# Reordered block pipeline of rank_edges: split table queries, earlier row one-hots, and a separate semaphore for the row PSUM banks

A Trainium2 kernel in raw Bass, reviewed for correctness before it was run.

## The reference

~~~python
import numpy as np
import jax
import jax.numpy as jnp
def _softmax(x, axis=-1):
    return jax.nn.softmax(x, axis=axis)
def _gelu(x):
    return jax.nn.gelu(x, approximate=True)
def _silu(x):
    return jax.nn.silu(x)
def _sigmoid(x):
    return jax.nn.sigmoid(x)
def _layernorm(x, axis=-1, eps=1e-05):
    m = jnp.mean(x, axis=axis, keepdims=True)
    v = jnp.var(x, axis=axis, keepdims=True)
    return (x - m) / jnp.sqrt(v + eps)
def _scatter_add(tgt, idx, src, axis=0):
    return tgt.at[idx].add(src)
def _segment_sum(src, seg, n):
    return jax.ops.segment_sum(src, seg, n)
kernel_name = 'mk_gnn_resnorm_d4_gnn_r64_fb22fd'
def setup_inputs(seed: int=0):
    np.random.seed(seed)
    _w = jnp.asarray
    def _rec_inputs():
        import jax
        import jax.numpy as jnp
        _gk = jax.random.key(seed)
        x = -0.0005121 + 1.001 * jax.random.normal(jax.random.fold_in(_gk, 1), (100000, 64), jnp.float32)
        src = jax.random.randint(jax.random.fold_in(_gk, 2), (25000,), 0, 100000, jnp.int32)
        dst = jax.random.randint(jax.random.fold_in(_gk, 3), (25000,), 0, 100000, jnp.int32)
        _o = jnp.argsort(dst, stable=True)
        src = src[_o]
        dst = dst[_o]
        edge_weight = jax.random.uniform(jax.random.fold_in(_gk, 13), (25000,), jnp.float32, 0.0, 0.999999)
        return (x, src, dst, edge_weight)
    x, src, dst, edge_weight = _rec_inputs()
    def _L0_gnn_setup():
        import jax, jax.numpy as jnp
        import numpy as np
        N_NODES = 50000
        N_EDGES = 12500
        IN_CH = 64
        OUT_CH = 64
        NHEAD = 8
        def _edge_softmax(e, dst, num_nodes):
            mx = jax.ops.segment_max(e, dst, num_segments=num_nodes)
            mx = jax.lax.stop_gradient(mx)
            ex = jnp.exp(e - mx[dst])
            s = jax.ops.segment_sum(ex, dst, num_segments=num_nodes)
            return ex / s[dst]
        key = jax.random.key(seed)
        ks = jax.random.split(key, 10)
        ndata = jax.random.normal(ks[0], (N_NODES, IN_CH), dtype=jnp.float32)
        src = jax.random.randint(ks[1], (N_EDGES,), 0, N_NODES)
        dst = jax.random.randint(ks[2], (N_EDGES,), 0, N_NODES)
        sc = 1.0 / np.sqrt(IN_CH)
        W1 = jax.random.normal(ks[3], (IN_CH, OUT_CH), dtype=jnp.float32) * sc
        b1 = jnp.zeros((OUT_CH,), dtype=jnp.float32)
        W2 = jax.random.normal(ks[4], (IN_CH, OUT_CH), dtype=jnp.float32) * sc
        b2 = jnp.zeros((OUT_CH,), dtype=jnp.float32)
        Wres = jax.random.normal(ks[5], (IN_CH, OUT_CH), dtype=jnp.float32) * sc
        bres = jnp.zeros((OUT_CH,), dtype=jnp.float32)
        m = jnp.ones((3, NHEAD, OUT_CH // NHEAD), dtype=jnp.float32)
        return {'ndata': ndata, 'src': src, 'dst': dst, 'W1': W1, 'b1': b1, 'W2': W2, 'b2': b2, 'Wres': Wres, 'bres': bres, 'm': m}
    _L0_gnn_all = _L0_gnn_setup()
    _L0_gnn_in = {k: v for k, v in _L0_gnn_all.items() if k in ('W1', 'b1', 'W2', 'b2', 'Wres', 'bres', 'm')}
    del _L0_gnn_all
    def _L1_gnn_setup():
        import jax, jax.numpy as jnp
        import numpy as np
        N_NODES = 100000
        N_EDGES = 25000
        F_IN = 64
        F_OUT = 64
        K = 6
        key = jax.random.key(seed)
        k1, k2, k3, k4 = jax.random.split(key, 4)
        x = jax.random.normal(k1, (N_NODES, F_IN), dtype=jnp.float32)
        edge_index = jax.random.randint(k2, (2, N_EDGES), 0, N_NODES, dtype=jnp.int64)
        edge_weight = jax.random.uniform(k3, (N_EDGES,), dtype=jnp.float32)
        W = jax.random.normal(k4, (K, F_IN, F_OUT), dtype=jnp.float32) * (1.0 / np.sqrt(F_IN))
        b = jnp.zeros((F_OUT,), dtype=jnp.float32)
        return {'x': x, 'edge_index': edge_index, 'edge_weight': edge_weight, 'W': W, 'b': b}
    _L1_gnn_all = _L1_gnn_setup()
    _L1_gnn_in = {k: v for k, v in _L1_gnn_all.items() if k in ('W', 'b')}
    del _L1_gnn_all
    def _L2_gnn_setup():
        import jax, jax.numpy as jnp
        import numpy as np
        N_NODES = 100000
        N_EDGES = 18750
        D_FEAT = 64
        key = jax.random.key(seed)
        k1, k2, k3 = jax.random.split(key, 3)
        h = jax.random.normal(k1, (N_NODES, D_FEAT), dtype=jnp.float32)
        edge_src = jax.random.randint(k2, (N_EDGES,), 0, N_NODES, dtype=jnp.int32)
        edge_dst = jax.random.randint(k3, (N_EDGES,), 0, N_NODES, dtype=jnp.int32)
        return {'h': h, 'edge_src': edge_src, 'edge_dst': edge_dst}
    _L2_gnn_all = _L2_gnn_setup()
    _L2_gnn_in = {k: v for k, v in _L2_gnn_all.items() if k in ()}
    del _L2_gnn_all
    def _L3_gnn_setup():
        import jax, jax.numpy as jnp
        import numpy as np
        N_NODES = 50000
        N_EDGES = 12500
        D_IN = 64
        D_HID = 128
        D_OUT = 64
        key = jax.random.key(seed)
        k0, k1, k2, k3 = jax.random.split(key, 4)
        x = jax.random.normal(k0, (N_NODES, D_IN), dtype=jnp.float32)
        edge_index = jax.random.randint(k1, (2, N_EDGES), 0, N_NODES, dtype=jnp.int32)
        W1 = jax.random.normal(k2, (2 * D_IN, D_HID), dtype=jnp.float32) * 0.05
        b1 = jnp.zeros((D_HID,), dtype=jnp.float32)
        W2 = jax.random.normal(k3, (D_HID, D_OUT), dtype=jnp.float32) * 0.05
        b2 = jnp.zeros((D_OUT,), dtype=jnp.float32)
        return {'x': x, 'edge_index': edge_index, 'W1': W1, 'b1': b1, 'W2': W2, 'b2': b2}
    _L3_gnn_all = _L3_gnn_setup()
    _L3_gnn_in = {k: v for k, v in _L3_gnn_all.items() if k in ('W1', 'b1', 'W2', 'b2')}
    del _L3_gnn_all
    return {'x': x, 'src': src, 'dst': dst, 'edge_weight': edge_weight, 'L0_gnn_W1': _L0_gnn_in['W1'], 'L0_gnn_b1': _L0_gnn_in['b1'], 'L0_gnn_W2': _L0_gnn_in['W2'], 'L0_gnn_b2': _L0_gnn_in['b2'], 'L0_gnn_Wres': _L0_gnn_in['Wres'], 'L0_gnn_bres': _L0_gnn_in['bres'], 'L0_gnn_m': _L0_gnn_in['m'], 'L1_gnn_W': _L1_gnn_in['W'], 'L1_gnn_b': _L1_gnn_in['b'], 'L3_gnn_W1': _L3_gnn_in['W1'], 'L3_gnn_b1': _L3_gnn_in['b1'], 'L3_gnn_W2': _L3_gnn_in['W2'], 'L3_gnn_b2': _L3_gnn_in['b2']}
def reference(x, src, dst, edge_weight, L0_gnn_W1, L0_gnn_b1, L0_gnn_W2, L0_gnn_b2, L0_gnn_Wres, L0_gnn_bres, L0_gnn_m, L1_gnn_W, L1_gnn_b, L3_gnn_W1, L3_gnn_b1, L3_gnn_W2, L3_gnn_b2):
    import jax
    import jax.numpy as jnp
    def _L0_gnn_ref(ndata, src, dst, W1, b1, W2, b2, Wres, bres, m):
        import jax, jax.numpy as jnp
        import numpy as np
        N_NODES = 50000
        N_EDGES = 12500
        IN_CH = 64
        OUT_CH = 64
        NHEAD = 8
        def _edge_softmax(e, dst, num_nodes):
            mx = jax.ops.segment_max(e, dst, num_segments=num_nodes)
            mx = jax.lax.stop_gradient(mx)
            ex = jnp.exp(e - mx[dst])
            s = jax.ops.segment_sum(ex, dst, num_segments=num_nodes)
            return ex / s[dst]
        N = ndata.shape[0]
        H = NHEAD
        loop = jnp.arange(N, dtype=src.dtype)
        s = jnp.concatenate([src, loop])
        d = jnp.concatenate([dst, loop])
        mn = jnp.min(ndata, axis=-1, keepdims=True)
        mx = jnp.max(ndata, axis=-1, keepdims=True)
        x = (ndata - mn) / (mx - mn + 1e-05)
        l = (x @ W1 + b1).reshape(N, H, -1)
        r = (x @ W2 + b2).reshape(N, H, -1)
        le = jax.nn.sigmoid(l[s] + l[d])
        re = jax.nn.sigmoid(r[s] + r[d])
        le = _edge_softmax(le, d, N)
        re = _edge_softmax(re, d, N)
        ft_r = jax.ops.segment_sum(r[s] * le, d, num_segments=N)
        ft_l = jax.ops.segment_sum(ft_r[s] * re, d, num_segments=N)
        h = (m[0] * ft_l).reshape(N, -1) + (x @ Wres + bres)
        return h
    def _L1_gnn_ref(x, edge_index, edge_weight, W, b):
        import jax, jax.numpy as jnp
        import numpy as np
        N_NODES = 100000
        N_EDGES = 25000
        F_IN = 64
        F_OUT = 64
        K = 6
        n = x.shape[0]
        row, col = (edge_index[0], edge_index[1])
        deg = jax.ops.segment_sum(edge_weight, row, num_segments=n)
        dis = jnp.where(deg > 0, jax.lax.rsqrt(jnp.maximum(deg, 1e-30)), 0.0)
        norm = -dis[row] * edge_weight * dis[col]
        def prop(t):
            return jax.ops.segment_sum(norm[:, None] * t[col], row, num_segments=n)
        Kc = W.shape[0]
        Tx0 = x
        out = Tx0 @ W[0]
        Tx1 = prop(Tx0)
        out = out + Tx1 @ W[1]
        for k in range(2, Kc):
            Tx2 = 2.0 * prop(Tx1) - Tx0
            out = out + Tx2 @ W[k]
            Tx0, Tx1 = (Tx1, Tx2)
        return jax.nn.relu(out + b)
    def _L2_gnn_ref(h, edge_src, edge_dst):
        import jax, jax.numpy as jnp
        import numpy as np
        N_NODES = 100000
        N_EDGES = 18750
        D_FEAT = 64
        n = h.shape[0]
        ones = jnp.ones(edge_src.shape[0], dtype=h.dtype)
        deg_out = jnp.maximum(jax.ops.segment_sum(ones, edge_src, num_segments=n), 1.0)
        deg_in = jnp.maximum(jax.ops.segment_sum(ones, edge_dst, num_segments=n), 1.0)
        inv_sqrt_out = jax.lax.rsqrt(deg_out)
        inv_sqrt_in = jax.lax.rsqrt(deg_in)
        w = inv_sqrt_out[edge_src] * inv_sqrt_in[edge_dst]
        m = h[edge_src] * w[:, None]
        h_out = jax.ops.segment_sum(m, edge_dst, num_segments=n)
        return h_out
    def _L3_gnn_ref(x, edge_index, W1, b1, W2, b2):
        import jax, jax.numpy as jnp
        import numpy as np
        N_NODES = 50000
        N_EDGES = 12500
        D_IN = 64
        D_HID = 128
        D_OUT = 64
        row, col = (edge_index[0], edge_index[1])
        x_row = x[row]
        x_col = x[col]
        h = jnp.concatenate([x_row, x_col - x_row], axis=1)
        h = jax.nn.relu(h @ W1 + b1)
        h = h @ W2 + b2
        out = jax.ops.segment_max(h, row, num_segments=x.shape[0])
        out = jnp.where(jnp.isfinite(out), out, jnp.zeros_like(out))
        return out
    edge_index = jnp.stack([src, dst])
    x = _layernorm(x + _L0_gnn_ref(x, src, dst, L0_gnn_W1, L0_gnn_b1, L0_gnn_W2, L0_gnn_b2, L0_gnn_Wres, L0_gnn_bres, L0_gnn_m), axis=-1)
    x = _layernorm(x + _L1_gnn_ref(x, edge_index, edge_weight, L1_gnn_W, L1_gnn_b), axis=-1)
    x = _layernorm(x + _L2_gnn_ref(x, src, dst), axis=-1)
    x = _layernorm(x + _L3_gnn_ref(x, edge_index, L3_gnn_W1, L3_gnn_b1, L3_gnn_W2, L3_gnn_b2), axis=-1)
    return x
_drawn_inputs = setup_inputs
def setup_inputs(seed=0):
    import zlib
    import numpy as np
    out = dict(_drawn_inputs(seed))
    spreads = {'L0_gnn_b1': (0.0, 0.8),
     'L0_gnn_b2': (0.0, 0.1),
     'L0_gnn_bres': (0.0, 0.1),
     'L0_gnn_m': (1.0, 0.2),
     'L1_gnn_b': (0.0, 0.1),
     'L3_gnn_b1': (0.0, 0.393),
     'L3_gnn_b2': (0.0, 0.1)}
    factors = {'L0_gnn_W1': 8.0}
    for name, (base, spread) in spreads.items():
        noise = np.random.default_rng([zlib.crc32(name.encode()), seed]).standard_normal(out[name].shape)
        drawn = base * np.exp(spread * noise) if base else spread * noise
        out[name] = jnp.asarray(drawn.astype(out[name].dtype))
    for name, factor in factors.items():
        out[name] = (out[name] * factor).astype(out[name].dtype)
    return out
~~~

## The kernel before

This version passed the check below.

Parts that the change does not touch are left out, as marked.

~~~python
import concourse.bass as bass
from concourse import mybir
from contextlib import ExitStack
FP32 = mybir.dt.float32
I32 = mybir.dt.int32
U32 = mybir.dt.uint32
F16 = mybir.dt.float16
BF16 = mybir.dt.bfloat16
ALU = mybir.AluOpType
ACT = mybir.ActivationFunctionType
AX = mybir.AxisListType
P = 128
D = 64
N = 100000
E = 25000
NT = -(-E // P)
SLOTS = NT * P
CT = 7
NCH = NT // CT
NONE = N
LO = 784
BLK = 4
NBLK = NT // BLK
META = 8
class Link:
    def __init__(self, eng, sem):
        self.eng, self.sem, self.base, self.k = eng, sem, 0, 0
    def __call__(self, ins):
        self.k += 1
        ins.then_inc(self.sem, 1)
        self.eng.wait_ge(self.sem, self.base + self.k)
        return ins
    def go(self, ins):
        self.k += 1
        ins.then_inc(self.sem, 1)
# ... lines 36 to 46 left out
def staged(eng, count, stages, links=()):
    lag = max(d for d, _ in stages)
    first = 2 * ((lag + 3) // 2)
    def step(t):
        for d, fn in stages:
            if 0 <= t - d < count:
                fn(t - d, (t - d) // 2, (t - d) % 2)
    for t in range(first - 2):
        step(t)
    before = [ln.base + ln.k for ln in links]
    step(first - 2)
    step(first - 1)
    start = [ln.base + ln.k for ln in links]
    per = [z - a for a, z in zip(before, start)]
# ... lines 61 to 69 left out
    for t in range(count // 2 * 2, count + lag):
        step(t)
def wait(eng, sem, value):
    if isinstance(value, int) and value <= 0:
        return
    eng.wait_ge(sem, value)
def pass_gate(nc, pool, gate, gates, value):
    pool.wait_ge(gates, value)
    nc.gpsimd.tensor_tensor(gate[:, 0:1], gate[:, 1:2], gate[:, 1:2], ALU.add).then_inc(gates, 1)
class Scope(ExitStack):
# ... lines 80 to 83 left out
    def sb(self, name, shape, dt=FP32):
        return self.enter_context(self.nc.sbuf_tensor(self.tag + name, shape, dt))
    def ps(self, name, shape, dt=FP32):
        return self.enter_context(self.nc.psum_tensor(self.tag + name, shape, dt))
    def sem(self, name):
        self.sems.append(self.nc.alloc_semaphore(self.tag + name))
        return self.sems[-1]
    def clear(self):
        if self.sems:
            self.nc.clear_and_free_semaphores(self.sems)
            self.nc.all_engine_barrier()
    def block(self):
        return self.enter_context(self.nc.Block())
def constants(nc, c):
    with Scope(nc, "const_") as s:
# ... lines 99 to 104 left out
        def _(pool):
# ... lines 106 to 108 left out
            for t in (c.ident, c.ones, c.tri, c.rank_mask):
                link(pool.memset(t[:, :], 1.0))
            link(pool.affine_select(out=c.ident[:, :], in_=c.ident[:, :], compare_op=ALU.is_equal, fill=0.0,
                                    base=0, pattern=[[-1, P]], channel_multiplier=1))
            link(pool.affine_select(out=c.tri[:, :], in_=c.tri[:, :], compare_op=ALU.is_gt, fill=0.0,
                                    base=0, pattern=[[1, P]], channel_multiplier=-1))
            own = c.rank_mask[:, (BLK - 1) * P:BLK * P]
            link(pool.affine_select(out=own, in_=own, compare_op=ALU.is_gt, fill=0.0,
                                    base=0, pattern=[[-1, P]], channel_multiplier=1))
            pool.nop().then_inc(made, 1)
        @block.vector
        def _(dve):
            dve.wait_ge(made, 1)
            link = Link(dve, s.sem("dve_linked"))
            link(nc.vector.tensor_copy(c.iota16[:, :], io[:, :]))
            link(nc.vector.tensor_copy(c.iota_part[:, :], pi[:, :]))
            link(nc.vector.tensor_copy(c.ident16[:, :], c.ident[:, :]))
            link(nc.vector.memset(c.ones16[:, :], 1.0))
            link(nc.vector.memset(c.w128_16[:, :], 128.0))
def load_edges(nc, c, src, dst, ew):
    full = E // NT
    rest = E - full * NT
    with Scope(nc, "edges_") as s:
        arrived = s.sem("arrived")
        cleared = s.sem("cleared")
        linked = s.sem("linked")
        hi_i = s.sb("hi_i", [P, NT], I32)
        lo_i = s.sb("lo_i", [P, NT], I32)
        block = s.block()
        @block.sync
        def _(sp):
            sp.wait_ge(cleared, 3)
            for a, t in ((src, c.src), (dst, c.dst), (ew, c.ew)):
                sp.dma_start(t[0:full, :], a[0:full * NT].rearrange("(p t) -> p t", t=NT)).then_inc(arrived, 16)
                sp.dma_start(t[full:full + 1, 0:rest], a[full * NT:E].rearrange("(a t) -> a t", a=1)).then_inc(arrived, 16)
        @block.vector
        def _(dve):
            link = Link(dve, linked)
            nc.vector.memset(c.src[:, :], NONE).then_inc(cleared, 1)
            nc.vector.memset(c.dst[:, :], NONE).then_inc(cleared, 1)
            nc.vector.memset(c.ew[:, :], 0.0).then_inc(cleared, 1)
            dve.wait_ge(cleared, 3)
            dve.wait_ge(arrived, 96)
            for v, key, u, g in ((c.src, c.key_s, c.node_s, c.safe_s), (c.dst, c.key_d, c.node_d, c.safe_d)):
                link(nc.vector.tensor_single_scalar(hi_i[:, :], v[:, :], 127, ALU.bitwise_and))
                link(nc.vector.tensor_single_scalar(lo_i[:, :], v[:, :], 7, ALU.logical_shift_right))
                link(nc.vector.tensor_copy(key[:, :, 0], hi_i[:, :]))
                link(nc.vector.tensor_copy(key[:, :, 1], lo_i[:, :]))
                link(nc.vector.tensor_copy(key[:, :, 2], v[:, :]))
                link(nc.vector.scalar_tensor_tensor(out=u[:, :], in0=key[:, :, 0], scalar=float(LO), in1=key[:, :, 1],
                                                    op0=ALU.mult, op1=ALU.add))
                link(nc.vector.tensor_scalar(g[:, :], key[:, :, 2], float(N - 1), None, ALU.min))
def rank_edges(nc, c, key, rank, count, tag):
    H = 512
    with Scope(nc, tag) as s:
        kc = [s.sb(f"keys{b}", [P, BLK, 3]) for b in range(2)]
        oh_hi = [s.sb(f"onehot_hi{b}", [P, BLK, P], BF16) for b in range(2)]
        oh_lo = [s.sb(f"onehot_lo{b}", [P, BLK, LO], BF16) for b in range(2)]
        oh_hiT = [s.sb(f"onehot_hiT{b}", [P, BLK * P], BF16) for b in range(2)]
        diag_hi = s.sb("diag_hi", [P, BLK, P], F16)
        diag_lo = s.sb("diag_lo", [P, BLK, P], F16)
        tab_h = [s.sb(f"count_high{b}", [P, LO], BF16) for b in range(2)]
        tab_l = [s.sb(f"count_low{b}", [P, LO], BF16) for b in range(2)]
        near = [s.sb(f"near{b}", [P, BLK]) for b in range(2)]
        far = s.sb("far", [P, BLK])
        equal = s.sb("equal", [P, BLK * P])
        picked = s.sb("picked", [P, LO])
        run = s.ps("running", [P, 1024])
        got = [s.ps(f"got{k}", [P, 1024]) for k in range(2)]
        row_hi = s.ps("row_hi", [P, 512])
        row_v = s.ps("row_v", [P, 512])
        keys_in, diags, rows, hots, queried, extracted, counted, high, low, dve_l, cleared = (s.sem(n) for n in (
            "keys_in", "diags", "rows", "hots", "queried", "extracted", "counted", "high", "low", "dve_linked", "cleared"))
        block = s.block()
        @block.scalar
        def _(act):
            def diagonals(n, m, b):
                act.wait_ge(keys_in, n + 1)
                wait(act, rows, n)
                for k in range(BLK):
                    nc.scalar.activation(diag_hi[:, k, :], c.ident16[:, :], ACT.Copy, scale=kc[b][:, k, 0:1])
                    last = nc.scalar.activation(diag_lo[:, k, :], c.ident16[:, :], ACT.Copy, scale=kc[b][:, k, 1:2])
                last.then_inc(diags, 1)
            def high_part(n, m, b):
                act.wait_ge(counted, n + 1)
                wait(act, queried, n * BLK)
                nc.scalar.activation(tab_h[b][:, :], run[:, 0:LO], ACT.Copy).then_inc(high, 1)
            staged(act, NBLK, [(0, diagonals), (2, high_part)])
        @block.tensor
        def _(pe):
            pe.wait_ge(cleared, 1)
            for a, z in ((0, H), (H, LO)):
                nc.tensor.matmul(run[:, a:z], tab_h[1][:, 0:P], tab_h[1][:, a:z], start=True, stop=False,
                                 skip_group_check=True)
            def add_counts(n, m, b):
                pe.wait_ge(hots, n + 1)
                wait(pe, low, n)
                for k in range(BLK):
                    for a, z in ((0, H), (H, LO)):
                        last = nc.tensor.matmul(run[:, a:z], oh_hi[b][:, k, :], oh_lo[b][:, k, a:z], start=False, stop=False,
                                                skip_group_check=True)
                last.then_inc(counted, 1)
            def query(n, m, b):
                for k in range(BLK):
                    wait(pe, extracted, n * BLK + k - 1)
                    hot = oh_hiT[b][:, k * P:(k + 1) * P]
                    for a, z in ((0, H), (H, LO)):
                        nc.tensor.matmul(got[k % 2][:, a:z], hot, tab_h[1 - b][:, a:z], start=True, stop=False)
                        last = nc.tensor.matmul(got[k % 2][:, a:z], hot, tab_l[1 - b][:, a:z], start=False, stop=True)
                    last.then_inc(queried, 1)
            def spread(n, m, b):
                pe.wait_ge(diags, n + 1)
                wait(pe, hots, n)
                hi, lo = (d[:, :, :].rearrange("p a b -> p (a b)") for d in (diag_hi, diag_lo))
                nc.tensor.matmul(row_hi[:, :], c.ones16[:, :], hi, start=True, stop=True)
                nc.tensor.matmul(row_v[:, :], c.ones16[:, :], hi, start=True, stop=False)
                nc.tensor.matmul(row_v[:, :], c.w128_16[:, :], lo, start=False, stop=True).then_inc(rows, 1)
            staged(pe, NBLK, [(2, add_counts), (2, query), (0, spread)])
        @block.vector
        def _(dve):
            v = nc.vector
            link = Link(dve, dve_l)
            for b in range(2):
                link(v.memset(tab_l[b][:, :], 0.0))
                link(v.memset(tab_h[b][:, :], 0.0))
            v.memset(picked[:, :], 0.0).then_inc(cleared, 1)
            dve.wait_ge(cleared, 1)
            def take_keys(n, m, b):
                wait(dve, diags, n - 1)
                v.tensor_scalar(kc[b][:, :, :].rearrange("p a b -> p (a b)"),
                                key[:, :, :].rearrange("p a b -> p (a b)")[:, bass.ds(n * (3 * BLK), 3 * BLK)],
                                1.0, None, ALU.mult).then_inc(keys_in, 1)
                dve.wait_ge(keys_in, n + 1)
            def hot_hi(n, m, b):
                wait(dve, counted, n - 1)
                link.go(v.tensor_tensor(oh_hi[b][:, :, :], c.iota16[:, 0:P].unsqueeze(1).to_broadcast([P, BLK, P]),
                                        kc[b][:, :, 0:1].to_broadcast([P, BLK, P]), ALU.is_equal))
            def hot_lo(k):
                return lambda n, m, b: link.go(v.tensor_scalar(oh_lo[b][:, k, :], c.iota16[:, :], kc[b][:, k, 1:2], None,
                                                               ALU.is_equal))
            def hot_rows(n, m, b):
                dve.wait_ge(rows, n + 1)
                link.go(v.tensor_scalar(oh_hiT[b][:, :], row_hi[:, :], c.iota_part[:, :], None, ALU.is_equal))
                for k in range(BLK):
                    w = (k + 1) * P
                    link(v.scalar_tensor_tensor(out=equal[:, 0:w], in0=row_v[:, 0:w], scalar=kc[b][:, k, 2:3],
                                                in1=c.rank_mask[:, BLK * P - w:BLK * P], op0=ALU.is_equal,
                                                op1=ALU.mult, accum_out=near[b][:, k:k + 1]))
                v.tensor_copy(far[:, 0:1], near[b][:, 0:1]).then_inc(hots, 1)
            def extract(k):
                def fn(n, m, b):
                    dve.wait_ge(queried, n * BLK + k + 1)
                    v.tensor_tensor_reduce(out=picked[:, :], in0=got[k % 2][:, 0:LO], in1=oh_lo[b][:, k, :], scale=1.0,
                                           scalar=0.0, op0=ALU.mult, op1=ALU.add,
                                           accum_out=far[:, k:k + 1]).then_inc(extracted, 1)
                    dve.wait_ge(extracted, n * BLK + k + 1)
                return fn
            def low_part(n, m, b):
                link.go(v.tensor_tensor(rank[:, bass.ds(n * BLK, BLK)], near[b][:, :], far[:, :], ALU.add))
                dve.wait_ge(high, n + 1)
                v.tensor_tensor(tab_l[b][:, :], run[:, 0:LO], tab_h[b][:, :], ALU.subtract).then_inc(low, 1)
                dve.wait_ge(low, n + 1)
            staged(dve, NBLK, [(0, take_keys), (1, hot_hi), (1, hot_lo(0)), (2, extract(0)), (1, hot_lo(1)), (2, extract(1)),
                               (1, hot_lo(2)), (2, extract(2)), (1, hot_lo(3)), (2, extract(3)), (2, low_part), (1, hot_rows)],
                   [link])
            link(v.tensor_copy(count[:, :], run[:, 0:LO]))
def node_table(nc, c, table):
    with Scope(nc, "nodes_") as s:
        ones = s.sb("ones", [P, LO])
        incl = s.sb("inclusive", [P, LO])
        has = s.sb("has", [P, LO])
        out = s.sb("entries", [P, LO, 4])
        base = [s.ps(f"base{k}", [P, 1]) for k in range(2)]
        summed = s.sem("summed")
        based = s.sem("based")
        dve_l = s.sem("dve_linked")
        stored = s.sem("stored")
        filled = s.sem("filled")
        block = s.block()
        @block.tensor
        def _(pe):
            for k in range(2):
                pe.wait_ge(summed, k + 1)
                nc.tensor.matmul(base[k][:, :], c.tri[:, :], incl[:, LO - 1:LO], start=True, stop=True).then_inc(based, 1)
        @block.vector
        def _(dve):
            link = Link(dve, dve_l)
            link(nc.vector.memset(ones[:, :], 1.0))
            for k, cnt in enumerate((c.count_s, c.count_d)):
                nc.vector.tensor_tensor_scan(out=incl[:, :], data0=ones[:, :], data1=cnt[:, :], initial=0.0,
                                             op0=ALU.mult, op1=ALU.add).then_inc(summed, 1)
                dve.wait_ge(summed, k + 1)
                dve.wait_ge(based, k + 1)
                link(nc.vector.tensor_scalar(incl[:, :], incl[:, :], base[k][:, :], None, ALU.add))
                link(nc.vector.tensor_tensor(out[:, :, 2 * k], incl[:, :], cnt[:, :], ALU.subtract))
                link(nc.vector.tensor_scalar(has[:, :], cnt[:, :], 0.0, None, ALU.is_gt))
                link(nc.vector.tensor_tensor(out[:, :, 2 * k + 1], incl[:, :], has[:, :], ALU.mult))
            nc.vector.tensor_copy(has[:, 0:1], incl[:, 0:1]).then_inc(filled, 1)
        @block.sync
        def _(sp):
            sp.wait_ge(filled, 1)
            sp.dma_start(table.rearrange("(p a) k -> p a k", p=P), out[:, :, :]).then_inc(stored, 16)
            sp.wait_ge(stored, 16)
class SmallGather:
    def __init__(self, nc, s, job, turn=0, shared=None):
        self.nc, (self.table, self.index, self.rows, self.words) = nc, job
        if shared:
            self.slots, self.got, self.gate, self.staged, self.gathered, self.taken, self.gates = shared
        else:
            self.slots = [s.sb(f"small_stage{b}", [P, CT], I32) for b in range(2)]
            self.got = [s.sb(f"small_rows{b}", [P, CT * self.words]) for b in range(2)]
# ... lines 320 to 324 left out
    def shared(self):
        return self.slots, self.got, self.gate, self.staged, self.gathered, self.taken, self.gates
    def stage(self, n, m, b):
        wait(self.nc.sync, self.gathered[b], (m + self.before * PAIRS) * (16 * CT))
        self.nc.sync.dma_start(self.slots[b][:, :], self.index[:, bass.ds(n * CT, CT)]).then_inc(self.staged[b], 16)
    def take(self, n, m, b):
        w = CT * self.words
        self.nc.sync.wait_ge(self.gathered[b], (m + self.before * PAIRS + 1) * (16 * CT))
        self.nc.sync.dma_start(self.rows.rearrange("p t k -> p (t k)")[:, bass.ds(n * w, w)],
                               self.got[b][:, :]).then_inc(self.taken[b], 16)
    def end(self, sp):
# ... lines 336 to 366 left out
CW = CT * P
ZERO = SLOTS
PAIRS = NCH // 2
EPS = 1e-5
def bc(ap, n):
    return ap.unsqueeze(2).to_broadcast([ap.shape[0], ap.shape[1], n])
def slot_rows(nc, link, row, slot, tmp_i, tmp_p, tmp_t):
    link(nc.vector.tensor_copy(tmp_i[:, :], slot))
# ... lines 375 to 378 left out
def edge_records(nc, c):
    with Scope(nc, "rec_") as s:
# ... lines 381 to 386 left out
        def _(dve):
# ... lines 388 to 401 left out
            def choose(out, has, x, y, y_add):
                ts_(ta[:, :], has, 0.0, ALU.is_gt)
                if y is None:
                    link(v.tensor_scalar(tb[:, :], x, -float(y_add), None, ALU.add))
                    tt_(tb[:, :], tb[:, :], ta[:, :], ALU.mult)
                    ts_(out, tb[:, :], float(y_add), ALU.add)
                else:
                    link(v.scalar_tensor_tensor(out=tb[:, :], in0=x, scalar=-float(y_add), in1=y,
                                                op0=ALU.add, op1=ALU.subtract))
# ... lines 411 to 432 left out
def sort_edges(nc, c, x, by_dst, by_src, out, iso):
    NB = 4
    W = 2 * D + META
# ... lines 436 to 499 left out
def order_marks(nc, c, sorted_rows, rec, vrow, same_row, far_row, last, tag, val_row=None):
    T0, T1 = P, NT - P
    with Scope(nc, tag) as s:
# ... lines 503 to 537 left out
        def _(dve):
# ... lines 539 to 550 left out
            for k in range(2):
                link(nc.vector.tensor_tensor(fl[k][:, :], vT[k][:, :], pv[k][:, :], ALU.is_equal))
                link(nc.vector.tensor_scalar(ng[k][:, :], fl[k][:, :], -1.0, 1e30, ALU.add, ALU.mult))
                link(nc.vector.tensor_tensor(nx[k][:, :], vT[k][:, :], nx[k][:, :], ALU.not_equal))
# ... lines 555 to 568 left out
def source_scale(nc, c, same_row, w_row, deg_row, dis_table):
    T0, T1 = P, NT - P
    HALF = SLOTS // 2
    with Scope(nc, "dis_") as s:
# ... lines 573 to 585 left out
        def row(a, h):
            return a[h * HALF:(h + 1) * HALF].rearrange("(a n) -> a n", a=1)
        @block.sync
        def _(sp):
# ... lines 590 to 631 left out
class Norm:
    def __init__(self, nc, s, c, n, rows=P, tag=""):
        self.nc, self.c, self.n = nc, c, n
        self.sum = s.sb(tag + "ln_sum", [rows, n])
        self.sq = s.sb(tag + "ln_sq", [rows, n, D])
        self.std = s.sb(tag + "ln_std", [rows, n])
        self.var_ready, self.rooted = s.sem(tag + "var_ready"), s.sem(tag + "rooted")
    def dve(self, dve, link, turn, y, out):
# ... lines 640 to 652 left out
def chunk_of(table, first_row, n, words):
    t = table[first_row:first_row + SLOTS, :].rearrange("(p t) k -> p (t k)", p=P)
    return t[:, bass.ds(n * (CT * words), CT * words)]
def flag_chunk(row, n, parts=P):
    return row[bass.ds(n * CW, CW)].rearrange("(a n) -> a n", a=1).to_broadcast([parts, CW])
def flat(t):
    return t.rearrange("p t k -> p (t k)")
def pieces():
    return ((0, 512), (512, CW))
def turn_64(nc, out, rows, ident, waits):
    if waits:
        return nc.tensor.matmul(out, rows, ident[:, :], start=True, stop=True)
    return nc.tensor.transpose(out, rows, ident[:, :])
class Gather:
    def __init__(self, nc, s, jobs, width):
# ... lines 668 to 692 left out
def load_weights(nc, c, a):
    with Scope(nc, "w_") as s:
# ... lines 695 to 703 left out
        def row(v):
            return v.rearrange("(a n) -> a n", a=1)
        src_part = [W1, W2, None, None, W2, None, None, None]
        dst_part = [W1, W2, W1, W2, None, W2, None, WR]
# ... lines 708 to 778 left out
def attention_sums(nc, c, by_dst, same, stash, d_table, x1_table, small):
    H0 = 4
    with Scope(nc, "att_") as s:
        xb = [s.sb(f"ends{b}", [P, CT, 2 * D]) for b in range(2)]
        fl = [s.sb(f"same{b}", [P, CW]) for b in range(2)]
        xn = s.sb("normed", [P, CT, 2 * D])
        low, high_, rng = (s.sb(n, [P, 2 * CT]) for n in ("low", "high", "range"))
        xnT = s.sb("normedT", [P, CW])
        sg = s.sb("sigmoid", [P, CT, 4 * D])
# ... lines 788 to 838 left out
        def _(pe):
            def turn(n, m, b):
                pe.wait_ge(normed, n + 1)
                for h, (k0, k1) in enumerate(((0, H0), (H0, CT))):
                    wait(pe, evac, 2 * n + h)
                    for k in range(k0, k1):
                        mm = nc.tensor.transpose(pT[:, (k - k0) * P:(k - k0 + 1) * P], xn[:, k, :], c.ident[:, :])
                    mm.then_inc(turned, 1)
            def multiply(n, m, b):
# ... lines 848 to 869 left out
        def _(act):
            def evacuate(h, n):
                k0, k1 = ((0, H0), (H0, CT))[h]
                act.wait_ge(turned, 2 * n + h + 1)
                wait(act, product, n * CT)
                nc.scalar.activation(xnT[:, k0 * P:k1 * P], pT[:, 0:(k1 - k0) * P], ACT.Copy).then_inc(evac, 1)
            def square(n, m, b):
                act.wait_ge(centred, n + 1)
# ... lines 878 to 881 left out
            def read_product(n, m, b):
# ... lines 883 to 894 left out
                nc.scalar.activation(eb[b][:, :, 2 * D:4 * D], sg[:, :, 2 * D:4 * D], ACT.Exp).then_inc(expd, 1)
            staged(act, NCH, [(0, lambda n, m, b: evacuate(0, n)), (1, square), (0, lambda n, m, b: evacuate(1, n)),
                              (1, root), (0, read_product)])
        @block.vector
        def _(dve):
# ... lines 900 to 905 left out
            def scale(n, m, b):
                dve.wait_ge(loaded[b], m * 16 + 16)
                x2 = xb[b][:, :, :].rearrange("p t (e k) -> p (t e) k", e=2)
                n2 = xn[:, :, :].rearrange("p t (e k) -> p (t e) k", e=2)
                link.go(v.tensor_reduce(low[:, :], x2, AX.X, ALU.min))
                link(v.tensor_reduce(high_[:, :], x2, AX.X, ALU.max))
                link.go(v.scalar_tensor_tensor(out=rng[:, :], in0=high_[:, :], scalar=EPS, in1=low[:, :],
                                               op0=ALU.add, op1=ALU.subtract))
                wait(dve, turned, 2 * n)
                link(v.tensor_tensor(n2, x2, bc(low[:, :], D), ALU.subtract))
                link(v.reciprocal(rng[:, :], rng[:, :]))
                v.tensor_tensor(n2, n2, bc(rng[:, :], D), ALU.mult).then_inc(normed, 1)
# ... lines 918 to 922 left out
            def scan(n, m, b):
                dve.wait_ge(turned2, n + 1)
                dve.wait_ge(flagged[b], m * 16 + 16)
                link.go(v.tensor_tensor_scan(out=sca[:, :], data0=fl[b][:, :], data1=pA[:, 0:CW], initial=ca[:, :],
                                             op0=ALU.mult, op1=ALU.add))
                link(v.tensor_tensor_scan(out=scb[:, :], data0=fl[b][0:D, :], data1=pB[0:D, 0:CW], initial=cb[:, :],
# ... lines 929 to 940 left out
            def conclude(n, m, b):
# ... lines 942 to 946 left out
                back_b = pB[:, 0:CT * D].rearrange("p (t k) -> p t k", k=D)
                link.go(v.tensor_tensor(t1[:, :, :], back_a[:, :, 0:D], t1[:, :, :], ALU.add))
                link.go(v.tensor_tensor(sl[:, :, :], back_a[:, :, D:P], sel, ALU.add))
                link(v.tensor_tensor(sr[:, :, :], back_b, ser, ALU.add))
                link.go(v.reciprocal(sl[:, :, :], sl[:, :, :]))
                link(v.reciprocal(sr[:, :, :], sr[:, :, :]))
                link.go(v.tensor_tensor(t1[:, :, :], t1[:, :, :], sl[:, :, :], ALU.mult))
                link(v.tensor_tensor(w3, sr[:, :, :], m0, ALU.mult))
                link.go(v.tensor_tensor(dv[b][:, :, :], t1[:, :, :], rd, ALU.subtract))
                link(v.tensor_tensor(sl[:, :, :], t1[:, :, :], ser, ALU.mult))
                link(v.tensor_tensor(sl[:, :, :], sl[:, :, :], w3, ALU.mult))
# ... lines 958 to 966 left out
def attention_out(nc, c, same, stash, d_table, x1_table):
    with Scope(nc, "ato_") as s:
# ... lines 969 to 1020 left out
        def _(dve):
# ... lines 1022 to 1024 left out
            def body(n, m, b):
# ... lines 1026 to 1036 left out
                dve.wait_ge(back, n + 1)
                rows = pR[:, 0:CT * D].rearrange("p (t k) -> p t k", k=D)
                link(v.tensor_tensor(y[:, :, :], rows, so[:, :, 2 * D:3 * D], ALU.mult))
                link(v.tensor_tensor(y[:, :, :], y[:, :, :], so[:, :, 3 * D:4 * D], ALU.add))
                norm.dve(dve, link, n, y[:, :, :], o[b][:, :, :])
# ... lines 1042 to 1044 left out
def chebyshev_start(nc, c, x1_table, t0_src, x2_table):
    with Scope(nc, "ch0_") as s:
# ... lines 1047 to 1104 left out
        def _(dve):
# ... lines 1106 to 1108 left out
            def body(n, m, b):
                dve.wait_ge(product, n + 1)
                g.wait(dve, m, b)
                wait(dve, stored[b], m * 16)
                rows = pR[:, 0:CW].rearrange("p (t k) -> p t k", k=P)
                at = bass.ds(n * (CT * D), CT * D)
                link(v.tensor_scalar(flat(c.acc[:, :, :])[:, at].rearrange("p (t k) -> p t k", k=D), rows[:, :, 0:D], 1.0, None, ALU.mult))
                link(v.tensor_scalar(flat(c.t_even[:, :, :])[:, at].rearrange("p (t k) -> p t k", k=D), g.buf[b][:, :, D:2 * D], 1.0, None, ALU.mult))
                link(v.scalar_tensor_tensor(out=y[:, :, :], in0=rows[:, :, D:P], scalar=0.0, in1=g.buf[b][:, :, D:2 * D],
                                            op0=ALU.max, op1=ALU.add))
                norm.dve(dve, link, n, y[:, :, :], o[b][:, :, :])
# ... lines 1120 to 1122 left out
def chebyshev_hop(nc, c, k_hop, same, p_in, p_out):
    with Scope(nc, f"hop{k_hop}_") as s:
        g = Gather(nc, s, [(p_in, c.idx["a4"], 0, D)], D) if k_hop else None
        fl = [s.sb(f"same{b}", [D, CW]) for b in range(2)]
        msg = [s.sb(f"messages{b}", [P, CT, D]) for b in range(2)]
        sc = s.sb("scan", [D, CW])
        ca = s.sb("carry", [D, 1])
        o = [s.sb(f"out{b}", [P, CT, D]) for b in range(2)] if k_hop < 4 else None
        sums_tmp = s.sb("product", [P, CT, D])
        pT = [s.ps(f"pT{b}", [D, 1024]) for b in range(2)]
# ... lines 1133 to 1135 left out
        fed, turned, scanned, back, finished, linked = (s.sem(n) for n in ("fed", "turned", "scanned", "back", "finished", "linked"))
        t_here = c.t_odd if k_hop % 2 else c.t_even
        block = s.block()
        @block.sync
# ... lines 1140 to 1155 left out
        def _(pe):
            def turn(n, m, b):
# ... lines 1158 to 1161 left out
                mm.then_inc(turned, 1)
            def rows(n, m, b):
                pe.wait_ge(scanned, n + 1)
                wait(pe, finished, n)
                for k in range(CT):
                    mm = nc.tensor.matmul(pR[:, k * P:(k + 1) * P], sc[:, k * P:(k + 1) * P], c.wp[:, k_hop, :], start=True, stop=True)
                mm.then_inc(back, 1)
            staged(pe, NCH, [(0, turn), (1, rows)])
        if k_hop < 4:
            @block.scalar
# ... lines 1172 to 1297 left out
def light_layer(nc, c, same, x2_table, x3_table, out):
    with Scope(nc, "lgt_") as s:
# ... lines 1300 to 1349 left out
        def _(dve):
# ... lines 1351 to 1353 left out
            def body(n, m, b):
# ... lines 1355 to 1364 left out
                dve.wait_ge(back, n + 1)
                rows = pR[:, 0:CT * D].rearrange("p (t k) -> p t k", k=D)
                link(v.tensor_tensor(y[:, :, :], rows, bc(ri[:, :], D), ALU.mult))
                link(v.tensor_tensor(y[:, :, :], y[:, :, :], g.buf[b][:, :, D:2 * D], ALU.add))
                norm.dve(dve, link, 2 * n, y[:, :, :], o[b][:, :, :])
# ... lines 1370 to 1373 left out
            staged(dve, NCH, [(0, body)], [link])
def edge_layer(nc, c, far, x3_table, out):
    with Scope(nc, "edg_") as s:
        g = Gather(nc, s, [(x3_table, c.idx["a6"], 0, D), (x3_table, c.idx["a5"], D, D)], 2 * D)
        sca = Scatter(nc, s, out, c.out_a)
        fl = [s.sb(f"far{b}", [P, CW]) for b in range(2)]
        hin = s.sb("hin", [P, CT, 2 * D])
        hT = s.sb("hT", [P, CW])
# ... lines 1382 to 1395 left out
        def _(sp):
            def body(n, m, b):
                g.sp(sp, n, m, b)
                wait(sp, finished, n - 1)
                sp.dma_start(fl[b][:, :], flag_chunk(far, n)).then_inc(loaded[b], 16)
            staged(sp, NCH, [(0, body)])
        @block.gpsimd
# ... lines 1403 to 1435 left out
        def _(dve):
# ... lines 1437 to 1439 left out
            def body(n, m, b):
# ... lines 1441 to 1450 left out
                dve.wait_ge(back, n + 1)
                rows = pR[:, 0:CT * D].rearrange("p (t k) -> p t k", k=D)
                link(v.tensor_tensor(y[:, :, :], rows, c.b32[:, :].unsqueeze(1).to_broadcast([P, CT, D]), ALU.add))
                link(v.tensor_tensor(y[:, :, :], y[:, :, :], g.buf[b][:, :, 0:D], ALU.add))
                norm.dve(dve, link, n, y[:, :, :], sca.buf[b][:, :, :])
# ... lines 1456 to 1458 left out
class Isolated:
    R = 125
    CG = 16
    CHUNKS = N // (R * CG)
    def __init__(self, nc, s, c, x, out, first, count):
        R, CG = self.R, self.CG
# ... lines 1465 to 1469 left out
        self.sq = [s.sb(f"iso_squares{j}", [R, CG, D]) for j in range(2)]
        self.low, self.inv = s.sb("iso_low", [R, CG]), s.sb("iso_inv", [R, CG])
        self.mean = [s.sb(f"iso_mean{j}", [R, CG]) for j in range(2)]
        self.std = [s.sb(f"iso_std{j}", [R, CG]) for j in range(2)]
# ... lines 1474 to 1487 left out
    def at(self, n):
        w = self.CG * D
        return bass.ds(n * w + self.first * w, w)
    def tensor(self, pe):
        nc, R, CG = self.nc, self.R, self.CG
# ... lines 1493 to 1507 left out
        staged(pe, self.count, [
            (0, lambda n, m, b: turn_and_multiply(0, self.xn, self.c.wiso, self.c.biso, n)),
            (1, lambda n, m, b: turn_and_multiply(1, self.x1, self.c.w1d, self.c.b1x, n))])
    def scalar(self, act):
        nc, R, CG = self.nc, self.R, self.CG
# ... lines 1513 to 1521 left out
        def root(j, n):
            act.wait_ge(self.summed[j], n + 1)
            if j == 0:
                nc.scalar.activation(self.std[0][:, :], self.std[0][:, :], ACT.Sqrt, bias=self.c.eps[0:R, :],
                                     scale=1.0 / D).then_inc(self.rooted[0], 1)
            else:
                nc.scalar.activation(self.std[1][:, :], self.std[1][:, :], ACT.Sqrt, bias=self.eps3[:, :],
                                     scale=(1.0 + EPS + EPS * EPS) / D).then_inc(self.rooted[1], 1)
# ... lines 1530 to 1533 left out
        staged(act, self.count, [
            (1, lambda n, m, b: evacuate(0, n)),
            (2, lambda n, m, b: square(0, n)),
            (0, lambda n, m, b: load(n, b)),
            (3, lambda n, m, b: square(1, n)),
            (2, lambda n, m, b: root(0, n)),
            (3, lambda n, m, b: root(1, n)),
            (2, lambda n, m, b: evacuate(1, n)),
            (3, lambda n, m, b: store(n, b))])
        for b in range(2):
            act.wait_ge(self.stored[b], self.count // 2 * 16)
    def vector(self, dve):
# ... lines 1546 to 1549 left out
        def scale(n, m, b):
            x = self.xb[b][:, :, :]
            dve.wait_ge(self.loaded[b], m * 16 + 16)
            link.go(v.tensor_reduce(self.low[:, :], x, AX.X, ALU.min))
            link(v.tensor_reduce(self.inv[:, :], x, AX.X, ALU.max))
            link.go(v.scalar_tensor_tensor(out=self.inv[:, :], in0=self.inv[:, :], scalar=EPS, in1=self.low[:, :],
                                           op0=ALU.add, op1=ALU.subtract))
            wait(dve, self.turned[0], n)
            link(v.tensor_tensor(self.xn[:, :, :], x, bc(self.low[:, :], D), ALU.subtract))
            link(v.reciprocal(self.inv[:, :], self.inv[:, :]))
            v.tensor_tensor(self.xn[:, :, :], self.xn[:, :, :], bc(self.inv[:, :], D), ALU.mult).then_inc(self.fed[0], 1)
# ... lines 1561 to 1565 left out
        def first_sum(n, m, b):
            dve.wait_ge(self.product[0], n + 1)
            rows = self.pR[0][:, :].rearrange("p (t k) -> p t k", k=D)
            link(v.tensor_tensor(self.y[0][:, :, :], rows, self.xb[b][:, :, :], ALU.add))
            centre(0, n)
        def second_sum(n, m, b):
            dve.wait_ge(self.product[1], n + 1)
            rows = self.pR[1][:, :].rearrange("p (t k) -> p t k", k=D)
            link(v.scalar_tensor_tensor(out=self.y[1][:, :, :], in0=rows, scalar=0.0, in1=self.x1[:, :, :],
                                        op0=ALU.max, op1=ALU.add))
            centre(1, n)
# ... lines 1577 to 1579 left out
        def normalise(j, n, b):
# ... lines 1581 to 1583 left out
            if j == 0:
                v.tensor_tensor(self.x1[:, :, :], self.y[0][:, :, :], scale_of, ALU.mult).then_inc(self.fed[1], 1)
                dve.wait_ge(self.fed[1], n + 1)
            else:
                v.tensor_tensor(self.o[b][:, :, :], self.y[1][:, :, :], scale_of, ALU.mult).then_inc(self.finished, 1)
                dve.wait_ge(self.finished, n + 1)
# ... lines 1590 to 1592 left out
        staged(dve, self.count, [
            (0, scale),
            (1, first_sum),
            (2, second_sum),
            (1, lambda n, m, b: variance(0, n)),
            (2, lambda n, m, b: variance(1, n)),
            (1, lambda n, m, b: normalise(0, n, b)),
# ... lines 1600 to 1610 left out
def index_arrays(nc, c):
    with Scope(nc, "idx_") as s:
# ... lines 1613 to 1615 left out
        FAR = float(4 * N)
# ... lines 1617 to 1661 left out
FIRST_ISO = 18
class Bag:
    pass
def build(nc, a, out):
    def dram(name, shape):
        return nc.dram_tensor(name, shape, FP32).ap()
# ... lines 1668 to 1737 left out
_INS = ['x', 'src', 'dst', 'edge_weight', 'L0_gnn_W1', 'L0_gnn_b1', 'L0_gnn_W2', 'L0_gnn_b2', 'L0_gnn_Wres', 'L0_gnn_bres',
        'L0_gnn_m', 'L1_gnn_W', 'L1_gnn_b', 'L3_gnn_W1', 'L3_gnn_b1', 'L3_gnn_W2', 'L3_gnn_b2']
def kernel(**inputs):
# ... lines 1741 to 1746 left out
    for name in _INS:
        a = _np.ascontiguousarray(inputs[name])
        arrays[f"in_{name}_dram"] = a
        args[name] = nc.dram_tensor(f"in_{name}_dram", a.shape, _mybir.dt.from_np(a.dtype), kind="ExternalInput").ap()
    out = nc.dram_tensor("out_0_dram", (N, D), _mybir.dt.float32, kind="ExternalOutput").ap()
# ... lines 1752 to 1755 left out
~~~

## The change

The edit shortens the per-block critical path of `rank_edges`. The first two count-table queries of a block now run on TensorE ahead of that block's `add_counts`, so VectorE can start extracting while the counts accumulate. `hot_rows` moves ahead of the extractions, and a new semaphore `rows_used` releases `row_hi` and `row_v` to the next `spread` early. `hots` is raised later by a small marker copy, once every one-hot of the block is finished.

~~~diff
--- before.py
+++ after.py
@@ -170,16 +170,17 @@
         tab_h = [s.sb(f"count_high{b}", [P, LO], BF16) for b in range(2)]
         tab_l = [s.sb(f"count_low{b}", [P, LO], BF16) for b in range(2)]
         near = [s.sb(f"near{b}", [P, BLK]) for b in range(2)]
         far = s.sb("far", [P, BLK])
+        read_mark = s.sb("read_mark", [P, 4])
         equal = s.sb("equal", [P, BLK * P])
         picked = s.sb("picked", [P, LO])
         run = s.ps("running", [P, 1024])
         got = [s.ps(f"got{k}", [P, 1024]) for k in range(2)]
         row_hi = s.ps("row_hi", [P, 512])
         row_v = s.ps("row_v", [P, 512])
-        keys_in, diags, rows, hots, queried, extracted, counted, high, low, dve_l, cleared = (s.sem(n) for n in (
-            "keys_in", "diags", "rows", "hots", "queried", "extracted", "counted", "high", "low", "dve_linked", "cleared"))
+        keys_in, diags, rows, rows_used, hots, queried, extracted, counted, high, low, dve_l, cleared = (s.sem(n) for n in (
+            "keys_in", "diags", "rows", "rows_used", "hots", "queried", "extracted", "counted", "high", "low", "dve_linked", "cleared"))
         block = s.block()
         @block.scalar
         def _(act):
             def diagonals(n, m, b):
@@ -200,31 +201,34 @@
             for a, z in ((0, H), (H, LO)):
                 nc.tensor.matmul(run[:, a:z], tab_h[1][:, 0:P], tab_h[1][:, a:z], start=True, stop=False,
                                  skip_group_check=True)
             def add_counts(n, m, b):
-                pe.wait_ge(hots, n + 1)
                 wait(pe, low, n)
                 for k in range(BLK):
                     for a, z in ((0, H), (H, LO)):
                         last = nc.tensor.matmul(run[:, a:z], oh_hi[b][:, k, :], oh_lo[b][:, k, a:z], start=False, stop=False,
                                                 skip_group_check=True)
                 last.then_inc(counted, 1)
-            def query(n, m, b):
-                for k in range(BLK):
+            def query(n, b, k0, k1):
+                for k in range(k0, k1):
                     wait(pe, extracted, n * BLK + k - 1)
                     hot = oh_hiT[b][:, k * P:(k + 1) * P]
                     for a, z in ((0, H), (H, LO)):
                         nc.tensor.matmul(got[k % 2][:, a:z], hot, tab_h[1 - b][:, a:z], start=True, stop=False)
                         last = nc.tensor.matmul(got[k % 2][:, a:z], hot, tab_l[1 - b][:, a:z], start=False, stop=True)
                     last.then_inc(queried, 1)
+            def first_queries(n, m, b):
+                pe.wait_ge(hots, n + 1)
+                wait(pe, low, n)
+                query(n, b, 0, 2)
             def spread(n, m, b):
                 pe.wait_ge(diags, n + 1)
-                wait(pe, hots, n)
+                wait(pe, rows_used, n)
                 hi, lo = (d[:, :, :].rearrange("p a b -> p (a b)") for d in (diag_hi, diag_lo))
                 nc.tensor.matmul(row_hi[:, :], c.ones16[:, :], hi, start=True, stop=True)
                 nc.tensor.matmul(row_v[:, :], c.ones16[:, :], hi, start=True, stop=False)
                 nc.tensor.matmul(row_v[:, :], c.w128_16[:, :], lo, start=False, stop=True).then_inc(rows, 1)
-            staged(pe, NBLK, [(2, add_counts), (2, query), (0, spread)])
+            staged(pe, NBLK, [(2, first_queries), (2, add_counts), (2, lambda n, m, b: query(n, b, 2, BLK)), (0, spread)])
         @block.vector
         def _(dve):
             v = nc.vector
             link = Link(dve, dve_l)
@@ -243,35 +247,39 @@
                 wait(dve, counted, n - 1)
                 link.go(v.tensor_tensor(oh_hi[b][:, :, :], c.iota16[:, 0:P].unsqueeze(1).to_broadcast([P, BLK, P]),
                                         kc[b][:, :, 0:1].to_broadcast([P, BLK, P]), ALU.is_equal))
             def hot_lo(k):
-                return lambda n, m, b: link.go(v.tensor_scalar(oh_lo[b][:, k, :], c.iota16[:, :], kc[b][:, k, 1:2], None,
-                                                               ALU.is_equal))
+                step = link.go if k < BLK - 1 else link
+                return lambda n, m, b: step(v.tensor_scalar(oh_lo[b][:, k, :], c.iota16[:, :], kc[b][:, k, 1:2], None,
+                                                            ALU.is_equal))
             def hot_rows(n, m, b):
                 dve.wait_ge(rows, n + 1)
                 link.go(v.tensor_scalar(oh_hiT[b][:, :], row_hi[:, :], c.iota_part[:, :], None, ALU.is_equal))
                 for k in range(BLK):
                     w = (k + 1) * P
                     link(v.scalar_tensor_tensor(out=equal[:, 0:w], in0=row_v[:, 0:w], scalar=kc[b][:, k, 2:3],
                                                 in1=c.rank_mask[:, BLK * P - w:BLK * P], op0=ALU.is_equal,
                                                 op1=ALU.mult, accum_out=near[b][:, k:k + 1]))
-                v.tensor_copy(far[:, 0:1], near[b][:, 0:1]).then_inc(hots, 1)
+                v.tensor_copy(read_mark[:, 0:1], near[b][:, 0:1]).then_inc(rows_used, 1)
             def extract(k):
                 def fn(n, m, b):
                     dve.wait_ge(queried, n * BLK + k + 1)
                     v.tensor_tensor_reduce(out=picked[:, :], in0=got[k % 2][:, 0:LO], in1=oh_lo[b][:, k, :], scale=1.0,
                                            scalar=0.0, op0=ALU.mult, op1=ALU.add,
                                            accum_out=far[:, k:k + 1]).then_inc(extracted, 1)
                     dve.wait_ge(extracted, n * BLK + k + 1)
                 return fn
+            def hots_made(n, m, b):
+                dve.wait_ge(rows_used, n + 1)
+                v.tensor_copy(read_mark[:, 2:3], near[b][:, 0:1]).then_inc(hots, 1)
             def low_part(n, m, b):
                 link.go(v.tensor_tensor(rank[:, bass.ds(n * BLK, BLK)], near[b][:, :], far[:, :], ALU.add))
                 dve.wait_ge(high, n + 1)
                 v.tensor_tensor(tab_l[b][:, :], run[:, 0:LO], tab_h[b][:, :], ALU.subtract).then_inc(low, 1)
                 dve.wait_ge(low, n + 1)
-            staged(dve, NBLK, [(0, take_keys), (1, hot_hi), (1, hot_lo(0)), (2, extract(0)), (1, hot_lo(1)), (2, extract(1)),
-                               (1, hot_lo(2)), (2, extract(2)), (1, hot_lo(3)), (2, extract(3)), (2, low_part), (1, hot_rows)],
-                   [link])
+            staged(dve, NBLK, [(0, take_keys), (1, hot_hi), (1, hot_lo(0)), (1, hot_rows), (2, extract(0)), (1, hot_lo(1)),
+                               (2, extract(1)), (1, hot_lo(2)), (2, extract(2)), (1, hot_lo(3)), (2, extract(3)),
+                               (1, hots_made), (2, low_part)], [link])
             link(v.tensor_copy(count[:, :], run[:, 0:LO]))
 def node_table(nc, c, table):
     with Scope(nc, "nodes_") as s:
         ones = s.sb("ones", [P, LO])
~~~

## The check

The check is the build for the chip, then a run in the instruction-level simulator with its race detector on. The run must end, and the outputs must be finite and agree with the reference within bounds. The ways it can end:

A. it passes
B. a data race: two accesses to the same memory (SBUF, PSUM or DRAM) that nothing orders, a PSUM bank conflict among them
C. a semaphore race: a wait that different increments can meet, or an increment or clear that is not ordered with a wait and can change what the wait sees
D. deadlock or hang: instructions wait on each other for ever, whether the build finds the cycle, the simulator stops, or the run times out
E. NaN or inf turns up in an output or on the way
F. wrong values: finite, but they differ from the reference by more than the check allows
G. a read of memory that was never written or still holds another tile's data, or an access out of bounds
H. the build refuses the kernel: no space, an operand or instruction that the hardware rules do not allow, or a check of the builder such as low-precision accumulation
I. the chip stops the program with an error

## The review, before the run

NT = 196, BLK = 4 and NBLK = 49. At step t VectorE runs `take_keys(t)`, the hot stages and `hots_made` for t-1, and the extracts and `low_part` for t-2. TensorE runs `first_queries`, `add_counts` and the remaining queries for t-2, then `spread(t)`.

**Deadlock.**
- `hot_rows(t-1)` waits `rows` ≥ t, which comes from `spread(t-1)` at TensorE step t-1. That spread needs `diags` ≥ t and `rows_used` ≥ t-1, and the latter is raised by `hot_rows(t-2)` at VectorE step t-1.
- The queries ahead of that spread need `extracted` up to 4(t-3)+2, which VectorE step t-1 supplies.
- `extract(0)` of t-2 needs `first_queries(t-2)`, which needs `hots` ≥ t-1 and `low` ≥ t-2. Both are raised at VectorE step t-1.
- `low_part(t-2)` needs `high` ≥ t-1, hence `counted` ≥ t-1 at TensorE step t. `diagonals(t)`, ahead of it on ScalarE, needs only `take_keys(t)` and `spread(t-1)`.
- No wait points forward. In the tail, step 50 runs only block 48's extracts and `low_part`, and `hots` has already reached 49 at step 49.

**One-hots to TensorE.** `add_counts` lost its `hots` wait, but `first_queries` of the same n precedes it in program order with `pe.wait_ge(hots, n + 1)`. Before that increment, `hot_lo(3)` is a full `link`, whose wait covers the earlier `go` calls, and `hot_rows` has linked `oh_hiT`.

**`oh_hiT[b]` written earlier.** `hot_rows(n)` overwrites what `query(n-2)` read. `extract(3)` of n-2, one step earlier, waited `queried` ≥ 4(n-2)+4. Safe.

**`oh_hi` and `oh_lo`.** `hot_hi(n)` waits `counted` ≥ n-1, so `add_counts(n-2)` is finished. The extracts of n-2 were waited in the previous step.

**`row_hi`, `row_v`.** `rows_used` is raised by a copy issued after the links that cover all five reads. `spread(n)` waits `rows_used` ≥ n.

**`got` banks.** k=0 waits 4n-1, so `extract(2)` of n-1 is finished. k=1 waits 4n and k=2 waits 4n+1. Each reuse of a bank pair is covered.

**Tables and `run`.** Queries of n read `tab_*[1-b]`, ready at `low` ≥ n. `high_part(n)` writes `tab_h[b]` after `queried` ≥ 4n. `add_counts(n)` does not touch the tables, so moving two queries ahead of it leaves the result unchanged. `run` still passes through `counted`, `high` and `low` in turn. PSUM use is 2+4+1+1 = 8 banks with no sharing.

**`read_mark`.** It is never read. Rewrites of column 0 are ordered by `dve.wait_ge(rows_used, n + 1)` in `hots_made`. Rewrites of column 2 are ordered by `hots`, then `queried`, then the wait in `extract(0)`.

**Least trusted place: `near` and `far` after `low_part`.** The rank add is `link.go`, and no linked instruction now follows it within the step. `near[b]`, read by `low_part(t-3)`, is rewritten by `hot_rows(t-1)` one step later, before the next link wait.

What orders them is `dve.wait_ge(low, n + 1)`, raised by the later `tab_l` subtract on the same queue. The Trainium skill (PSUM page) calls the VectorE queue strict FIFO and says engine-attached updates fire on instruction completion. The passing version already relies on a last instruction's increment covering earlier ones: `diagonals` issues eight activations and only `last.then_inc(diags, 1)`. `far` is additionally covered by the links in `hot_rows` before `extract(0)`.

**Link counts.** Each step makes 1+4+5+1 = 11 increments, as before, and steps 2 and 3 are both full, so `per` stays right. The outstanding `go` at the loop edge is counted in `ln.base + ln.k`.

**Semaphores.** `rows_used` and `hots` each have one incrementing engine and grow monotonically to 49.

**Build and numerics.** The change adds 16 bytes per partition and one semaphore. Operand forms and dtypes are of kinds already present, and the arithmetic is unchanged. `near[b][:, 0:1]` is written before both marker copies read it.

Chances: A 87%, B 6%, C 1%, D 3%, E 0.5%, F 1%, G 0.5%, H 1%, I 0%.

Forecast: A.

## The result

The version passed the check.

## An earlier try

An earlier version of this change failed with a data race:

~~~text
RaceCondition: Single-core race (core 0)
WRITE(rank_s_keys0) without proper synchronization with prior op READ(rank_s_keys0) which is DVE instruction #76, but this WRITE is only synchronized with DVE instructions through #75.
Prior Instruction I-753 : DVE TensorScalarPtr out=[dt.bfloat16@rank_s_onehot_lo0_set+784:[[3136, 128], [1, 784]]] in=[dt.float16@iota16_set:[[784, 128], [1, 784]], dt.float32@rank_s_keys0_set+4:[[12, 128], [1, 1]]] op0=AluOpType.is_equal reverse0=False op1=AluOpType.bypass reverse1=False apply_transpose=False is_tensor_scalar_addr=False is_scalar_tensor_tensor=False is_tensor_tensor_scan=False negate_second_output=False  update:S[rank_s_dve_linked]++1
Current Instruction I-759 : DVE TensorScalarPtr wait:S[rank_s_diags]>=1 out=[dt.float32@rank_s_keys0_set:[[12, 128], [1, 12]]] in=[dt.float32@key_s_set+24:[[588, 128], [1, 12]], 1] op0=AluOpType.mult reverse0=False op1=AluOpType.bypass reverse1=False apply_transpose=False is_tensor_scalar_addr=False is_scalar_tensor_tensor=False is_tensor_tensor_scan=False negate_second_output=False  update:S[rank_s_keys_in]++1
~~~

From that version to this one:

~~~diff
--- before.py
+++ after.py
@@ -242,20 +242,21 @@
                 v.tensor_scalar(kc[b][:, :, :].rearrange("p a b -> p (a b)"),
                                 key[:, :, :].rearrange("p a b -> p (a b)")[:, bass.ds(n * (3 * BLK), 3 * BLK)],
                                 1.0, None, ALU.mult).then_inc(keys_in, 1)
                 dve.wait_ge(keys_in, n + 1)
             def hot_hi(n, m, b):
                 wait(dve, counted, n - 1)
                 link.go(v.tensor_tensor(oh_hi[b][:, :, :], c.iota16[:, 0:P].unsqueeze(1).to_broadcast([P, BLK, P]),
                                         kc[b][:, :, 0:1].to_broadcast([P, BLK, P]), ALU.is_equal))
             def hot_lo(k):
-                return lambda n, m, b: link.go(v.tensor_scalar(oh_lo[b][:, k, :], c.iota16[:, :], kc[b][:, k, 1:2], None,
-                                                               ALU.is_equal))
+                step = link.go if k < BLK - 1 else link
+                return lambda n, m, b: step(v.tensor_scalar(oh_lo[b][:, k, :], c.iota16[:, :], kc[b][:, k, 1:2], None,
+                                                            ALU.is_equal))
             def hot_rows(n, m, b):
                 dve.wait_ge(rows, n + 1)
                 link.go(v.tensor_scalar(oh_hiT[b][:, :], row_hi[:, :], c.iota_part[:, :], None, ALU.is_equal))
                 for k in range(BLK):
                     w = (k + 1) * P
                     link(v.scalar_tensor_tensor(out=equal[:, 0:w], in0=row_v[:, 0:w], scalar=kc[b][:, k, 2:3],
                                                 in1=c.rank_mask[:, BLK * P - w:BLK * P], op0=ALU.is_equal,
                                                 op1=ALU.mult, accum_out=near[b][:, k:k + 1]))
                 v.tensor_copy(read_mark[:, 0:1], near[b][:, 0:1]).then_inc(rows_used, 1)
~~~

## Which parts matter

Each of these was run through the same check:

- the change without its part at lines 247 to 257 (from `return lambda n, m, b: link.go(v.tensor_scalar(oh_lo[b][:, k, :], c.io`) of the kernel before: deadlocked ("DeadlockException: Deadlock detected! / simulate(): machine quiescent with 52 timeline(s) still parked — deadlock: /   core 0 I-1085: parked on SemWait { wait: SyncWait { sync_type: semaphore, id: 97, ant_name: Some("barrier_Pool_Activation_PE_DVE_SP_release"), wait_mode: sem_ge_imm, wait_value: Some(1), wait_reg: None }, receive_overhead_ns: 0 }")

## Why

**The keys buffer decides it.** `take_keys` rewrites `kc[b]`, and `hot_hi`, `hot_lo` and `hot_rows` read it one step later. In the passing kernel before, `hot_rows` ran last in the step. Its `link` calls came after all four `hot_lo` calls, so every key read was waited for before the next `take_keys`. The new order puts `hot_rows` right after `hot_lo(0)`, which leaves `hot_lo(1)` to `hot_lo(3)` behind its waits.

The earlier try shows the cost. The write reads `key_s_set+24`. With `n * (3 * BLK)` = 12n, that is `take_keys(2)`, which writes buffer 0. The read uses `keys0_set+4` and output offset 784, and 3k+1 = 4 gives k = 1, so it is `hot_lo(1)` of block 0.

At step 1 no extract and no `low_part` run yet. The only wait on a VectorE increment between the two was `dve.wait_ge(rows_used, n + 1)`, and it covers the mark copy issued just before `hot_lo(1)`. That fits "synchronized with DVE instructions through #75" and a read at #76. The remaining wait, `diags` >= 1, comes from ScalarE and says nothing about this VectorE read.

The repair is `step = link.go if k < BLK - 1 else link`. VectorE now waits after `hot_lo(3)`, and so, by the shared count, for every linked instruction issued before it. From step 2 on, the waits on `extracted` and `low` follow the `hot_lo` calls as well. By the code, with a wait taken to cover the VectorE instructions issued before the one it waits on, the gap therefore opened only while the pipeline filled. Both `link` and `link.go` add one to the count, so the 11 increments per step stand.

**Reading past the last wait.** The words "through #75" show the detector treating a wait as covering a prefix of the engine's instructions. For the detector, that also settles `near` and `far`. The rank add is a `link.go`, but `dve.wait_ge(low, n + 1)` waits on a later VectorE instruction of the same function.

**`rows_used`.** On VectorE, the `rows_used` copy in `hot_rows(n)` comes before the wait in `hots_made(n)`. On TensorE, `spread(n + 1)` also waits for that increment through `wait(pe, rows_used, n)`. The run without lines 247 to 257 restores the copy that increments `hots`, so nothing raises `rows_used` and both waits can never be met. That accounts for the deadlock.

The printed timeline is only parked at a barrier across the engines, so the link to `rows_used` is read from the code. That run also removes the `hot_lo` repair, and says nothing about it by itself.

**The mark's target.** The old copy wrote `far[:, 0:1]`. In the new order `extract(0)` of the same step writes that column next, and its `queried` wait does not depend on the copy. Writing `read_mark` avoids two unordered writes. Keeping `far` in the new order, with `rows_used` still raised, was not run.

**TensorE order.** `first_queries` took over `pe.wait_ge(hots, n + 1)` and repeats `wait(pe, low, n)`, which `add_counts` keeps. The second is needed because the queries read `tab_h[1 - b]` and `tab_l[1 - b]`, which `low_part(n - 1)` completes. Leaving it only in `add_counts` would put it after the first two queries (not run). `got` is still guarded by `wait(pe, extracted, n * BLK + k - 1)`.

**Not settled.** No run isolates the `read_mark` buffer, the added `low` wait or the split of the queries. No run shows whether the new order is faster.

## On a chip

The pass leaves open whether, on silicon, a wait on a later VectorE instruction also guarantees that earlier ones have finished with their operands, on which the rewrite of `near`, and that of `far` at step 50, depend. This rests on the Trainium skill, whose PSUM page calls the VectorE queue strict FIFO with updates fired on completion, and whose VectorE page warns that the pipeline drain alone does not make a same-engine read-after-write safe. No chip run is shown, and nothing shown says whether the reordering saves time.

## The review in hindsight

The forecast was right. The decisive steps were the trace showing that "No wait points forward" and the argument that a last instruction's increment covers earlier ones. The detector's "through #75" supports the second.

There is a real gap. The review never lists `kc[b]`, the buffer on which the earlier try failed. It mentions the new `link` only under one-hots for TensorE: "`hot_lo(3)` is a full `link`, whose wait covers the earlier `go` calls". The line also orders the key reads before `take_keys` two blocks later, which is what the earlier try lacked.

The place named as least trusted, `near` and `far`, has a wait in the same function. At step 50 no `hot_rows` runs, so there the links do not additionally cover `far`. The thinner spot was step 1, where neither extracts nor `low_part` run and the `link` alone closes the gap. Listing the readers of `kc[b]` and walking steps 1 and 2 would have shown this from the code. None of the review's checks would have named the race on the keys in a version with plain `link.go` there.

## What to carry to other kernels

When a stage that carries waits is moved earlier in an engine's step, list every instruction that now falls behind its last wait, and find what orders their reads before the buffer is next written. Walk the pipeline's fill steps separately, since the stages whose waits cover the gap in steady state may not run yet. When one semaphore is split in two, check that each new wait has an increment that meets it, because a wait left without one parks its engine for ever.
